# A change to a kernel

A Trainium2 kernel in raw Bass. Each change is traced through the code before it is run; then its result is given, and at the end why.

## The inputs

The reference program's inputs, by name, type and shape:

~~~text
x: float32 [1250, 1024]
src: int32 [20000]
dst: int32 [20000]
edge_type_8: int32 [20000]
L0_gnn_weight: float32 [8, 1024, 1024]
L0_gnn_root: float32 [1024, 1024]
L0_gnn_bias: float32 [1024]
L0_gnn_w_gate: float32 [2048, 1024]
L0_gnn_b_gate: float32 [1024]
L1_gnn_W: float32 [1024, 1024]
L1_gnn_b: float32 [1024]
~~~

## The kernel

This version passes the check below. Parts that the changes do not touch are left out, as marked.

~~~python
import concourse.bass as bass
from concourse import mybir
from contextlib import ExitStack
F32 = mybir.dt.float32
F32R = mybir.dt.float32r
F16 = mybir.dt.float16
BF16 = mybir.dt.bfloat16
I32 = mybir.dt.int32
U16 = mybir.dt.uint16
ALU = mybir.AluOpType
ACT = mybir.ActivationFunctionType
AXIS_X = mybir.AxisListType.X
P = 128
N, D, R, E = 1250, 1024, 8, 20000
NT = (N + P - 1) // P
NPAD = NT * P
LAST = N - (NT - 1) * P
KT = D // P
HW = 512
# ... lines 20 to 70 left out
        self.eng, self.sem, self.at = eng, sem, 0
    def link(self, ins):
        ins.then_inc(self.sem, 1)
        self.at = self.at + 1
        self.eng.wait_ge(self.sem, self.at)
def gnn_resnorm_kernel(nc, x, src, dst, edge_type, w_rel, w_root, b_root, w_gate, b_gate, w_gcn, b_gcn, out):
# ... lines 77 to 79 left out
    agg_d = dram("agg", (NPAD, HW))
# ... lines 81 to 87 left out
    with ctx:
# ... lines 89 to 110 left out
        WORK = place("WORK", [P, 7 * D], F32, "work")
# ... lines 112 to 115 left out
        xhi = XHI[:, :].rearrange("p (k n) -> p k n", k=KT)
        xlo = XLO[:, :].rearrange("p (k n) -> p k n", k=KT)
        rows_hi, rows_lo = (place(name, [P, KT * NPAD], F32, at_name)[:, :].rearrange("p (k n) -> p k n", k=KT)
                            for name, at_name in (("ROWS_HI", "xt_hi"), ("ROWS_LO", "xt_lo")))
        GCN = 2 * KT * HW
        gcn_hi = XHI[:, 0:GCN].rearrange("p (k n) -> p k n", k=KT)
        gcn_lo = XLO[:, D:D + GCN].rearrange("p (k n) -> p k n", k=KT)
        UT = GCN
        ut_hi, ut_lo = XHI[:, UT:UT + D], XLO[:, UT + D:UT + 2 * D]
        sp0_hi, sp0_lo = SPHI[:, 0:D], SPLO[:, 0:D]
        BIAS_GATE = place("BIAS_GATE", [P, D], F32, "xt_lo")
        GATE_UPPER = place("GATE_UPPER", [P, 2, D], F32, "w_hi")
        BIAS_GCN = place("BIAS_GCN", [P, D], F32, "xt_hi", 4 * NPAD * 4)
        wraw = place("WRAW", [P, 2 * KT * HW], F32, "w_lo")[:, :].rearrange("p (b k n) -> p b k n", b=2, k=KT)
        gcn_raw = place("GCNRAW", [P, GCN], F32, "xt_lo", D * 4)[:, :].rearrange("p (k n) -> p k n", k=KT)
        whi = WHI[:, :].rearrange("p (b k n) -> p b k n", b=2, k=KT)
        wlo = WLO[:, :].rearrange("p (b k n) -> p b k n", b=2, k=KT)
        hhi = WHI[:, :].rearrange("p (s n) -> p s n", s=KT)
        hlo = WLO[:, :].rearrange("p (s n) -> p s n", s=KT)
        sp_hi = SPHI[:, :].rearrange("p (r n) -> p r n", r=SLOTS)
        sp_lo = SPLO[:, :].rearrange("p (r n) -> p r n", r=SLOTS)
        HST_HI = place("HST_HI", [P, D], F32R, "stage")
        HST_LO = place("HST_LO", [P, D], F32R, "xt_hi", (UT + D) * 4)
        CIN = [place("CIN0", [P, NPAD], U16, "raw_w"), place("CIN1", [P, NPAD], U16, "stage")]
        U = WORK[:, 0:NT * HW].rearrange("p (g n) -> p g n", g=NT)
        COUNT = WORK[:, 0:NT * NPAD // 2].bitcast(U16)
        RAW2 = place("RAW2", [P, 2, HW], F32, "raw_w")
# ... lines 143 to 149 stand in the diff
        TANH_MAIN = place("TANH", [P, D], F32, "early")[:, :]
        TANH_SECOND = WORK[:, 5 * D:6 * D]
        GATE = [place("GATE", [P, D], F32, "split_hi", 4 * D)[:, :], WORK[:, 0:D]]
        TANH_ODD = WORK[:, D:2 * D]
        X1 = [place("X1", [P, D], F32, "split_lo", 4 * D)[:, :], WORK[:, 5 * D:6 * D]]
        HLAST = place("HLAST", [P, 2, D], F32R, "work")
        res = [WORK[:, (2 + b) * D:(3 + b) * D] for b in range(2)]
        result = [WORK[:, (5 + b) * D:(6 + b) * D] for b in range(2)]
        KEYHOT = place("KEYHOT", [P, 2, CHUNK, NKEY], F16, "split_hi")
        GRPHOT = place("GRPHOT", [P, 2, CHUNK, NT], F16, "split_hi", 2 * CHUNK * NKEY * 2)
        LOCHOT = place("LOCHOT", [P, 2, CHUNK, P], F16, "split_lo")
        LANEHOT = place("LANEHOT", [P, CHUNK, P], F16, "split_lo")
        SAME = place("SAME", [P, CHUNK, EPART], F16, "split_lo", 4 * KB)
        DSTHOT = place("DSTHOT", [P, HOTS, NCOL], BF16, "split_hi")
        SRCHOT = place("SRCHOT", [P, HOTS, P], BF16, "raw_w", KB)
        TALLY = place("TALLY", [P, 2, NCOL], I32, "split_hi", HOTS * NCOL * 2)
        WORTH = place("WORTH", [P, ETILES], F32, "raw_w")
        FIELDS = place("FIELDS", [P, 5, ETILES], I32, "split_lo")
        PADREC = place("PADREC", [P, ETILES, 4], I32, "split_hi")
        BEFORE = [place(f"BEFORE{b}", [P, CHUNKS, CHUNK, NT], F32, "work", b * 4 * ECOL * NT) for b in range(2)]
        EDGE_IN = place("EDGE_IN", [EROWS, 3, 2 * EPART], I32, "work", 4 * ECOL * NT)
        EDGE_F = place("EDGE_F", [EROWS, 3, 2 * EPART], F32, "work", 4 * ECOL * NT + 3 * KB)
        EDGE_LOC = place("EDGE_LOC", [EROWS, 2 * EPART], I32, "work")
        EDGE_16 = place("EDGE_16", [EROWS, 2, 2 * EPART], F16, "work", KB)
        KEY_PART = place("KEY_PART", [EPART, CHUNK, NKEY], F32, "work", 4 * ECOL * NT)
        GRP_PART = place("GRP_PART", [EPART, CHUNK, 2, NT], F32, "work", 4 * ECOL * NT + 4 * CHUNK * NKEY)
        fields_at = 8 * ECOL * NT
# ... lines 177 to 242 left out
        def sem(name):
            return ctx.enter_context(nc.semaphore(name))
# ... lines 245 to 281 left out
        src_fields = sem("src_fields")
        src_hot_ready = sem("src_hot_ready")
        cells_done = sem("cells_done")
        deg_max_ready = sem("deg_max_ready")
        deg_max_turned = sem("deg_max_turned")
        large_ready = sem("large_ready")
        cells_taken = sem("cells_taken")
        cells_added = sem("cells_added")
        count_out = sem("count_out")
        work_clear = sem("work_clear")
        rows_free = sem("rows_free")
        got = [sem(f"got{b}") for b in range(RAWS)]
        row_scaled = sem("row_scaled")
        row_added = sem("row_added")
        msg_hi = sem("msg_hi")
        msg_split = sem("msg_split")
        tri_ready = sem("tri_ready")
        tri_done = sem("tri_done")
        tri_added = sem("tri_added")
        agg_out = sem("agg_out")
        u0_in = [sem(f"u0_in{b}") for b in range(4)]
        u0_summed = sem("u0_summed")
        u0_turned = sem("u0_turned")
        u0_hi = sem("u0_hi")
        u0_split = sem("u0_split")
        upper_done = sem("upper_done")
        upper_taken = sem("upper_taken")
        bias_in = sem("bias_in")
# ... lines 310 to 315 stand in the diff
        gcn_high_done = sem("gcn_high_done")
        gcn_split = [sem(f"gcn_split{h}") for h in range(2)]
        mixed = sem("mixed")
        u_ready = sem("u_ready")
        u_turned = sem("u_turned")
        u_hi = sem("u_hi")
        u_split = sem("u_split")
        tanh_done = sem("tanh_done")
        z_done = sem("z_done")
        z_read = sem("z_read")
        x1_ready = sem("x1_ready")
        x1_turned = sem("x1_turned")
        x1_hi = sem("x1_hi")
        x1_split = sem("x1_split")
        x1_out = [sem(f"x1_out{b}") for b in range(2)]
        var_ready = sem("var_ready")
        rstd_ready = sem("rstd_ready")
        h_done = sem("h_done")
        h_hi = sem("h_hi")
        h_split = sem("h_split")
        h_out = sem("h_out")
        h_in = [sem(f"h_in{s}") for s in range(KT)]
        c_in = [sem(f"c_in{b}") for b in range(2)]
        c_high = sem("c_high")
        c_split = sem("c_split")
        conv_done = sem("conv_done")
        conv_read = sem("conv_read")
        res_in = [sem(f"res_in{b}") for b in range(2)]
# ... lines 344 to 348 left out
        dve_chain = sem("dve_chain")
        pool_chain = sem("pool_chain")
        block = ctx.enter_context(nc.Block())
        def tanh_of(t):
            if t == 1:
                return TANH_SECOND
            return TANH_ODD if t % 2 else TANH_MAIN
# ... lines 356 to 364 left out
        def gate_upper_of(t):
            if t == 1:
                return rows_hi.rearrange("p k n -> p (k n)")[:, 0:2 * D].rearrange("p (h n) -> p h n", h=2)[:, :, HW:D]
            return (X1[0] if t == 0 else GATE_UPPER[:, t % 2, :]).rearrange("p (h n) -> p h n", h=2)
# ... lines 369 to 388 left out
        def _(sp):
# ... lines 390 to 399 left out
                if t >= 2:
                    sp.wait_ge(x_turned, 2 * (t - 1))
                rows = min(P, N - t * P)
                sp.dma_start(XIN[0:rows, t % 2, :], x[t * P:t * P + rows, :]).then_inc(x_in[t % 2], 16)
            load_x(0)
            load_x(1)
            for k in range(KT):
                load_slice(0, k, w_rel[0], 0)
            for i, a in enumerate((src, dst, edge_type)):
                sp.dma_start(EDGE_IN[:, i, :], a.rearrange("(r q) -> r q", r=EROWS)).then_inc(edges_in, 16)
            load_x(2)
            load_x(3)
            for k in range(KT):
                load_slice(1, k, w_rel[1], 0)
                if 1 <= k < NT - 3:
                    load_x(3 + k)
            for h in range(2):
                for i in range(1 - h, R // 2):
                    for b in range(2):
                        weight = w_rel[bass.ds(2 * i + b, 1), :, :].rearrange("a p n -> (a p) n")
                        load_unit(2 * i + (b + h * R), b, weight, h)
            for n, (weight, h) in enumerate([(w_root, 0), (w_root, 1), (w_gate[D:2 * D], 0), (w_gate[D:2 * D], 1)]):
                load_unit(UNITS_Y + n, n % 2, weight, h)
            def load_gate_slice(b, s):
                k, h = b * (KT // 2) + s % (KT // 2), s // (KT // 2)
                sp.dma_start(wraw[:, b, s, :], w_gate[k * P:(k + 1) * P, h * HW:(h + 1) * HW]).then_inc(w_in[b][s], 16)
            root_d, gate_d, upper_d = (y_d[u * NPAD:(u + 2) * NPAD, :].rearrange("(h n) c -> n h c", h=2)
# ... lines 427 to 435 stand in the diff
                    sp.wait_ge(tri_done, 2 * NTRI)
                if t == 1:
                    sp.wait_ge(u_ready, 2)
                    sp.wait_ge(u0_turned, NT)
                if t == 2:
                    sp.wait_ge(upper_done, 2 * NT)
                for b in range(2):
                    sp.wait_ge(y_out[b], 16 * ((UNITS_Y + 4) * NT // 2 + t + 1))
                after(sp, mixed, t - 1)
                for rows, part in ((GATE[t % 2].rearrange("p (h n) -> p h n", h=2), gate_d), (gate_upper_of(t), upper_d)):
                    sp.dma_start(rows, part[bass.ds(t * P, P), :, :]).then_inc(gate_in[t % 2], 16)
            def load_rows(t):
                after(sp, mixed, t)
                rows = min(P, N - t * P)
                sp.dma_start(XROWS[0:rows, :], x[t * P:t * P + rows, :]).then_inc(rows_in, 16)
            def load_u0(t):
                after(sp, u0_summed, t - 3)
                for part, rows in ((rows_hi, agg_d[t * P:(t + 1) * P, :]),
                                   (rows_lo, y_d[(UNITS_Y * NT + t) * P:(UNITS_Y * NT + t + 1) * P, :])):
                    sp.dma_start(row_slot(part, t), rows.rearrange("p (k n) -> p k n", k=2)).then_inc(u0_in[t % 4], 16)
            for b in range(2):
                sp.wait_ge(y_out[b], 16 * (UNITS_Y + 2) * NT // 2)
            sp.wait_ge(agg_out, 16)
            for t in range(NT):
                landed((UNITS_Y + 3) * NT + max(0, t - 1) - 1)
                if t < KT:
                    load_gate_slice(0, t)
                if t > 4:
                    load_u0(t - 5)
            for t in range(NT // 2):
                sp.wait_ge(gemm_done, (UNITS_Y + 4) * NT)
                load_u0(t + NT // 2)
                load_gate_slice(1, t)
            for t in range(NT // 2, KT):
                sp.wait_ge(upper_done, 2 * (t - 2))
                load_gate_slice(1, t)
# ... lines 472 to 484 stand in the diff
                if t + 1 < NT:
                    load_gate(t + 1)
                load_rows(t)
                if t + 3 < NT:
                    load_u(t + 3)
            def load_c(d, b):
                after(sp, c_split, d - 1)
                sp.dma_start(CIN[b][:, :], count_d[:, bass.ds(d * NPAD, NPAD)]).then_inc(c_in[b], 16)
            def load_res(d, b):
                after(sp, out_ready, d - 1)
                sp.dma_start(res[b], x1_d[bass.ds(d * P, P), :]).then_inc(res_in[b], 16)
            sp.wait_ge(tanh_done, NT)
            load_c(0, 0)
            sp.wait_ge(z_done, NT)
            sp.wait_ge(z_read, NT)
            for s in range(KT):
                sp.wait_ge(h_out, 32 * (s + 1))
                sp.dma_start(hhi[:, s, :].bitcast(F32), hhi_d[s * P:(s + 1) * P, :]).then_inc(h_in[s], 16)
                sp.dma_start(hlo[:, s, :].bitcast(F32), hlo_d[s * P:(s + 1) * P, :]).then_inc(h_in[s], 16)
            load_c(1, 1)
            for b in range(2):
                sp.wait_ge(x1_out[b], 16 * NT // 2)
            sp.wait_ge(h_done, NT)
            sp.dma_start(BIAS_GCN[:, :], b_gcn.partition_broadcast(P)).then_inc(bias1_in, 16)
            for b in range(2):
                load_res(b, b)
            for i in range(1, NT // 2):
# ... lines 512 to 515 left out
        def _(pool):
# ... lines 517 to 545 left out
            def scatter_half(i, b, peeled):
                if not peeled:
                    pool.wait_ge(scattered[b], i * (16 * RING))
                col = bass.ds(i * (2 * RING) + b * RING, RING)
# ... lines 550 to 553 left out
                for j in range(RING):
                    pool.indirect_dma_start(
                        out=rec_d, out_offset=bass.IndirectOffsetOnAxis(ap=IDX[0:EPART, b, j:j + 1], axis=0),
# ... lines 557 to 583 left out
            def bias_into_sums(run):
                pool.dma_start(U[:, 0, :], b_root[run * HW:(run + 1) * HW].partition_broadcast(P)).then_inc(bias_in, 16)
# ... lines 586 to 593 left out
            for run in range(2):
# ... lines 595 to 597 left out
                for tile in range(ETILES):
# ... lines 599 to 601 left out
                    pool.indirect_dma_start(
                        out=raw[slot], out_offset=None, in_=y_d[0:(run + 1) * YROWS, :],
                        in_offset=bass.IndirectOffsetOnAxis(ap=REC[:, tile, 0:1], axis=0),
                        bounds_check=(run + 1) * YROWS - 1, oob_is_err=False).then_inc(got[slot], 16)
                if run == 0:
                    pool.wait_ge(tri_added, NTRI)
                    pool.dma_start(agg_d[0:NPAD, :].rearrange("(g p) n -> p g n", p=P), U).then_inc(agg_out, 16)
# ... lines 609 to 630 left out
        def _(pe):
# ... lines 632 to 784 left out
            def turn_u(t):
                pe.wait_ge(u_ready, t + 1)
                after(pe, u_split, t)
                for k in range(KT // 2):
                    last = pe.transpose(PM[:, 0, k * P:(k + 1) * P], USUM[:, HW + k * P:HW + (k + 1) * P], IDENT[:, :])
                last.then_inc(u_turned, 1)
            def gate(t, h):
# ... lines 792 to 798 left out
                after(pe, z_read, t if t > 2 else t - 1)
# ... lines 800 to 809 left out
            def turn_x1(t):
                pe.wait_ge(x1_ready, t + 1)
                after(pe, x1_split, t)
                for k in range(KT):
                    last = pe.transpose(PM[:, 2 + k // 4, (k % 4) * P:(k % 4 + 1) * P], X1[t % 2][:, k * P:(k + 1) * P], IDENT[:, :])
                last.then_inc(x1_turned, 1)
            def conv_in(t, h):
                if h == 0:
                    pe.wait_ge(x1_split, t + 1)
                    if t == 0:
                        pe.wait_ge(z_read, 2)
                    elif t == NT - 2:
                        pe.wait_ge(z_read, NT)
# ... lines 823 to 837 left out
            gate(0, 0)
            gate(0, 1)
            turn_u(2)
            gate(1, 0)
            gate(1, 1)
            gate(2, 0)
            turn_x1(0)
            gate(2, 1)
# ... lines 846 to 848 left out
            gate(3, 0)
            for i in range(1, NT - 3):
                turn_x1(i)
                gate(i + 2, 1)
# ... lines 853 to 855 left out
                gate(i + 3, 0)
            turn_x1(NT - 3)
            gate(NT - 1, 1)
# ... lines 859 to 919 left out
        def _(act):
# ... lines 921 to 935 left out
            def store_y(i, jt):
# ... lines 937 to 939 left out
                act.dma_start(y_d[bass.ds(q * P, P), :], STAGE[:, b, :]).then_inc(y_out[b], 16)
# ... lines 941 to 998 left out
                for s in range(start, end):
                    if s % 2 == 0:
                        tile_end(s)
                    if s > STEPS_GEMM:
                        take_upper(s - STEPS_GEMM - 1)
                        store_upper(s - STEPS_GEMM - 1)
                    for tri in tris.get(s, ()):
                        if run is None:
                            take_counts(tri)
                        else:
                            message(tri, run)
            x_high(0)
            for k in range(KT):
                if k == 2:
                    x_high(1)
                act.wait_ge(w_in[0][k], 16)
                w_high(k, whi[:, 0, :, :], wraw[:, 0, :, :])
            for jt in range(TILES_BODY - 1):
                evac(0, jt)
                store_y(0, jt)
                if jt + 2 < NT:
                    x_high(jt + 2)
                w_high_next(0, jt)
            steps(SUBSTEPS, RUN0_FROM - LEAD, COUNT_TRIS)
            act.wait_ge(sorted_in, 16)
            steps(RUN0_FROM - LEAD, RUN1_FROM - LEAD, ahead(RUN0_TRIS), 0)
            steps(RUN1_FROM - LEAD, TURN0_STEP, ahead(RUN1_TRIS), 1)
            def gcn_high(h, ks):
# ... lines 1027 to 1033 stand in the diff
                act.wait_ge(u_turned, t + 1)
                if t > 1:
                    act.wait_ge(z_done, t if t > 2 else t - 1)
                nc.scalar.activation(u_parts(t)[0], PM[:, 0, :], ACT.Copy).then_inc(u_hi, 1)
            def tanh_u(t):
                act.wait_ge(u_ready, t + 1)
                if t not in (1, 3):
                    after(act, mixed, t - 1)
                nc.scalar.activation(tanh_of(t), USUM, ACT.Tanh).then_inc(tanh_done, 1)
            def h_high(t, d0, d1):
                act.wait_ge(h_done, t + 1)
                act.wait_ge(dinv_src_ready, 2)
                for half, d_ap in ((0, d0), (1, d1)):
                    nc.scalar.activation(d_ap, PG[:, h_bank(t) + half, :], ACT.Copy, scale=DINV_SRC[:, bass.ds(t, 1)]).then_inc(h_hi, 1)
            def x1_high(t):
                act.wait_ge(x1_turned, t + 1)
                if t == 0:
                    act.wait_ge(z_done, 2)
                elif t == NT - 2:
                    act.wait_ge(z_done, NT)
                else:
                    act.wait_ge(h_done, t if t < NT - 2 else t - 1)
                for half in range(2):
                    nc.scalar.activation(x1_parts(t)[0][:, half * HW:(half + 1) * HW], PM[:, 2 + half, :], ACT.Copy).then_inc(x1_hi, 1)
                act.dma_start(x1_d[bass.ds(t * P, P), :], X1[t % 2]).then_inc(x1_out[t % 2], 16)
            def h_store(t):
                act.wait_ge(h_split, t + 1)
                act.dma_start(hhi_d[bass.ds(t * P, P), :], HST_HI[:, :].bitcast(F32)).then_inc(h_out, 16)
                act.dma_start(hlo_d[bass.ds(t * P, P), :], HST_LO[:, :].bitcast(F32)).then_inc(h_out, 16)
            def staged_h(t):
                if t == 0:
                    for b in range(2):
                        act.wait_ge(y_out[b], 16 * (UNITS_Y + 6) * NT // 2)
                after(act, h_out, t * 32)
                h_high(t, HST_HI[:, 0:HW], HST_HI[:, HW:D])
            u_high(0)
            tanh_u(0)
            steps(TURN0_STEP, STEPS_ALL - 1)
            gcn_high(0, range(EARLY))
            steps(STEPS_ALL - 1, STEPS_ALL)
            u_high(1)
            tanh_u(1)
            gcn_high(0, range(EARLY, KT))
            steps(STEPS_ALL, STEPS_ALL + 1)
# ... lines 1078 to 1085 stand in the diff
                    h_store(i - 1)
                u_high(i + 3)
                tanh_u(i + 3)
                staged_h(i)
            x1_high(NT - 3)
            h_store(NT - 4)
            x1_high(NT - 2)
            staged_h(NT - 3)
            h_store(NT - 3)
            x1_high(NT - 1)
            h_high(NT - 2, HLAST[:, 0, 0:HW], HLAST[:, 0, HW:D])
            def counts_high(d, b):
                act.wait_ge(c_in[b], (d - b) * 8 + 16)
                act.wait_ge(h_done, NT if d > 0 else NT - 1)
                if d == 0:
                    act.wait_ge(x1_out[0], 16 * NT // 2)
                after(act, conv_done, d - 1)
                nc.scalar.activation(counts_of(d, b)[0].rearrange("p (s n) -> p s n", s=NT),
                                     CIN[b][:, :].rearrange("p (n s) -> p s n", s=NT), ACT.Copy).then_inc(c_high, 1)
            counts_high(0, 0)
            h_high(NT - 1, ut_hi[:, 0:HW], ut_hi[:, HW:D])
            counts_high(1, 1)
            act.wait_ge(h_out, 32 * KT)
            for b in range(2):
                act.wait_ge(x1_out[b], 16 * NT // 2)
            def store(d, b, rows):
                act.wait_ge(out_ready, d + 1)
                if rows == P:
                    act.dma_start(out[bass.ds(d * P, P), :], result[b]).then_inc(out_done[b], 16)
# ... lines 1115 to 1125 left out
        def _(dve):
# ... lines 1127 to 1159 left out
            def edge_fields():
# ... lines 1161 to 1168 left out
                V.scalar_tensor_tensor(KEY[:, :], T_GRPF[:, :], float(R), T_TYPE, ALU.mult, ALU.add)
                V.scalar_tensor_tensor(REC[0:EPART, 0:ECOL, 0], T_TYPE, float(NPAD), T_SRC, ALU.mult, ALU.add)
                link(V.scalar_tensor_tensor(REC[0:EPART, 0:ECOL, 3], T_GRPF[:, :], 2048.0, T_SRC, ALU.mult, ALU.add))
# ... lines 1172 to 1191 left out
            def degrees():
# ... lines 1193 to 1196 left out
                link(V.tensor_scalar(T10[:, 0, :], DEG[:, :], 1.0 / PER, None, ALU.mult))
# ... lines 1198 to 1211 left out
            def group_starts():
# ... lines 1213 to 1218 left out
                link(V.scalar_tensor_tensor(CARRY[:, :, :], T10[:, 3, :].unsqueeze(1).to_broadcast([P, CHUNKS, NT]), float(PER),
                                            CARRY[:, :, :], ALU.mult, ALU.add))
# ... lines 1221 to 1224 left out
            def windows():
# ... lines 1226 to 1229 left out
                link(V.tensor_scalar(GROUP[:, 1, :], BASE_I[0:1, :], float(NT), None, ALU.mult))
                link(V.tensor_scalar(BASE_I[:, :], BASE_I[:, :], P - 1, None, ALU.bitwise_and))
                link(V.tensor_scalar(MASK[:, 1, :], BASE_I[:, :], LANE[:, 0:1], None, ALU.is_gt))
                link(V.tensor_scalar(MASK[:, 0, :], MASK[:, 1, :], -1.0, 1.0, ALU.mult, ALU.add))
# ... lines 1234 to 1245 left out
            def ranks_a(c):
# ... lines 1247 to 1250 left out
                link(V.tensor_tensor(same, same, LESS[:, :].unsqueeze(1).to_broadcast([EPART, CHUNK, EPART]), ALU.mult))
# ... lines 1252 to 1254 left out
            def shares(c):
                dve.wait_ge(looked_up, c + 1)
                V.tensor_tensor(GRP_PART[:, :, :, :], PM[0:EPART, 0, 0:2 * CHUNK * NT].rearrange("p (e a g) -> p e a g", e=CHUNK, a=2),
                                GRPHOT[0:EPART, 0, :, :].unsqueeze(2).to_broadcast([EPART, CHUNK, 2, NT]), ALU.mult)
                V.tensor_tensor(KEY_PART[:, 0:12, :].rearrange("p (b e) k -> p b (e k)", b=2), PM[0:EPART, 1:3, 0:6 * NKEY],
                                KEYHOT[0:EPART, 0, 0:12, :].rearrange("p (b e) k -> p b (e k)", b=2), ALU.mult)
                link(V.tensor_tensor(KEY_PART[:, 12:CHUNK, :].rearrange("p e k -> p (e k)"), PM[0:EPART, 3, 0:4 * NKEY],
                                     KEYHOT[0:EPART, 0, 12:CHUNK, :].rearrange("p e k -> p (e k)"), ALU.mult))
                V.tensor_reduce(FIRST[:, :], GRP_PART[:, :, :, :].rearrange("p e a g -> p e (a g)"), AXIS_X, ALU.add)
                link(V.tensor_reduce(SHARE[:, :], KEY_PART[:, :, :], AXIS_X, ALU.add))
            def positions(c):
# ... lines 1266 to 1268 left out
                link(V.tensor_scalar(O_THIRD[:, :], O_POS[:, :], 1.0, 1.0 / PER, ALU.subtract, ALU.mult))
                link(V.tensor_scalar(O_ROW[:, :], O_THIRD[:, :], ROUND, ROUND, ALU.add, ALU.subtract))
                V.tensor_copy(O_LANE[:, :], O_ROW[:, :])
                link(V.scalar_tensor_tensor(O_THIRD[:, :], O_ROW[:, :], -float(PER), O_POS[:, :], ALU.mult, ALU.add))
                V.tensor_scalar(O_TILE[:, :], O_LANE[:, :], 7, None, ALU.logical_shift_right)
                link(V.tensor_scalar(O_LANE[:, :], O_LANE[:, :], P - 1, None, ALU.bitwise_and))
                link(V.scalar_tensor_tensor(O_THIRD[:, :], O_TILE[:, :], float(PER), O_THIRD[:, :], ALU.mult, ALU.add))
                V.scalar_tensor_tensor(ADDR[:, cols], O_LANE[:, :], float(ETILES), O_THIRD[:, :], ALU.mult, ALU.add).then_inc(pos_ready, 1)
# ... lines 1277 to 1312 left out
            def clear_counts():
                link(V.memset(WORK[:, 0:NT * NPAD // 2].bitcast(I32), 0))
                for g in range(NT):
                    own = COUNT[:, g * NPAD:(g + 1) * NPAD].rearrange("p (n s) -> p n s", s=NT)[:, :, g]
                    last = V.tensor_scalar(own, IDENT[:, :], 1.0 if g % 2 else 2.0, None, ALU.mult)
                link(last)
            def count_setup():
# ... lines 1320 to 1328 left out
                link(V.scalar_tensor_tensor(t_far, t_dst, float(P), REC[:, :, 2].bitcast(F32), ALU.mult, ALU.add))
                V.tensor_scalar(WORTH[:, :], t_odd, float(HIGH_CELL - 1), 1.0, ALU.mult, ALU.add)
                link(V.tensor_tensor(t_far.rearrange("p (t e) -> p t e", e=PER), t_far.rearrange("p (t e) -> p t e", e=PER),
                                     BASE[:, :].unsqueeze(2).to_broadcast([P, NTRI, PER]), ALU.subtract))
                link(V.scalar_tensor_tensor(CELL[:, :], t_far, float(NT // 2), t_half, ALU.mult, ALU.add))
            def count_hot(tri):
                after(dve, cells_done, tri - 1)
                for e in range(PER):
                    tile = PER * tri + e
                    last = V.tensor_scalar(DSTHOT[:, tile % HOTS, :], COLS[:, :], CELL[:, tile:tile + 1], WORTH[:, tile:tile + 1],
                                           ALU.is_equal, ALU.mult)
                last.then_inc(hot_ready, 1)
            def count_add(tri):
                at = dve.value_load(GROUP[0:1, 1, tri:tri + 1], min_val=0, max_val=(NPAD - P - 1) * NT)
                dve.wait_ge(cells_taken, tri + 1)
                acc = COUNT[:, bass.ds(at, P * NT)]
# ... lines 1345 to 1349 left out
                if tri + 1 < NTRI:
                    count_hot(tri + 1)
                else:
                    count_add(tri)
            def add_row(tri, e, run):
                row, n = run * ETILES + PER * tri + e, run * NTRI + tri
                this = raw[row % RAWS]
                dve.wait_ge(got[row % RAWS], 16 * (row // RAWS + 1))
                if e == 1:
                    dve.wait_ge(row_scaled, n + 1)
                else:
                    dve.wait_ge(row_added, (PER - 1) * n + e - 1)
                V.scalar_tensor_tensor(this, this, REC[:, PER * tri + e, 1:2].bitcast(F32), raw[(row - 1) % RAWS], ALU.mult,
                                       ALU.add).then_inc(row_added, 1)
            def msg_low(tri, run):
                row, slot = run * ETILES + PER * tri + PER - 1, tri % SLOTS
                dve.wait_ge(msg_hi, run * NTRI + tri + 1)
                V.tensor_tensor(sp_lo[:, slot, :], raw[row % RAWS], sp_hi[:, slot, :].bitcast(F32),
                                ALU.subtract).then_inc(msg_split, 1)
            def first_part(tri):
                return dve.value_load(GROUP[0:1, 0, tri:tri + 1], min_val=0, max_val=NT - 2)
            def msg_add(tri, run, part, following=None):
                dve.wait_ge(tri_done, tri + (run * NTRI + 1))
                for m in range(2):
                    acc = U[:, bass.ds(part, 2), :][:, m, :]
                    last = V.scalar_tensor_tensor(acc, PM[:, tri % SLOTS, :], MASK[:, m, tri:tri + 1], acc, ALU.mult, ALU.add)
                last.then_inc(tri_added, 1)
                part = None if following is None else first_part(following)
# ... lines 1378 to 1384 stand in the diff
                part = first_part(done) if done >= 0 else None
                for e in range(2, PER):
                    add_row(tri, e, run)
                if done >= 0:
                    msg_add(done, run, part)
                msg_low(tri, run)
            def last_adds(run):
                part = first_part(NTRI - (SLOTS - 1))
                for tri in range(NTRI - (SLOTS - 1), NTRI):
                    part = msg_add(tri, run, part, tri + 1 if tri + 1 < NTRI else None)
            def u0_sum(t):
                dve.wait_ge(u0_in[t % 4], 32 * (t // 4 + 1))
                rows = row_slot(rows_hi, t)
                V.tensor_tensor(rows, rows, row_slot(rows_lo, t), ALU.add).then_inc(u0_summed, 1)
            def u0_low(t):
                dve.wait_ge(u0_hi, t + 1)
                V.tensor_tensor(turned_slot(xlo, t), PG[:, 0, :].rearrange("p (k n) -> p k n", n=P),
                                turned_slot(xhi, t).bitcast(F32), ALU.subtract).then_inc(u0_split, 1)
            def upper_gate_work(s):
                t, odd = divmod(s - (STEPS_GEMM - 7), 2)
                if 0 <= t < NT and not odd:
                    u0_sum(t)
                t, odd = divmod(s - (STEPS_GEMM - 2), 2)
                if 0 <= t < NT and not odd:
                    u0_low(t)
            def steps(start, end, tris={}, tri_step=None, messages={}, run=None):
                for s in range(start, end):
                    for tri in tris.get(s, ()):
# ... lines 1413 to 1429 left out
            def start_sums(run):
                dve.wait_ge(bias_in, run * 16 + 16)
                V.tensor_copy(U[:, 1:NT, :], U[:, 0:1, :].to_broadcast([P, NT - 1, HW])).then_inc(work_clear, 1)
                dve.wait_ge(work_clear, run + 1)
            clear_counts()
            steps(2 * SORT_TILES + 1, SETUP_STEP)
            count_setup()
            count_hot(0)
            steps(SETUP_STEP, SUMS0_STEP, COUNT_TRIS, count_step)
            for row in raw[:4]:
                V.memset(row, 0.0)
            dve.wait_ge(count_out, 16)
            for row in raw[4:]:
                last = V.memset(row, 0.0)
            last.then_inc(rows_free, 1)
            start_sums(0)
            steps(SUMS0_STEP, RUN0_FROM - LEAD)
            dve.wait_ge(dinv_ready, 1)
            even_odd = DINV[:, :].rearrange("p (a b) -> p a b", b=2)
            for b, worth in enumerate((0.5, 1.0)):
                V.tensor_scalar(DINV_SRC[:, :].rearrange("p (a b) -> p a b", b=2)[:, :, b], even_odd[:, :, b], worth, None,
                                ALU.mult).then_inc(dinv_src_ready, 1)
            dve.wait_ge(deg_max_turned, 1)
            link(V.tensor_reduce(DEG_MAX[0:1, :], PM[0:1, 3, 0:P], AXIS_X, ALU.max))
            V.tensor_scalar(LARGE[:, :], DEG_MAX[0:1, :], float(EXACT), None, ALU.is_gt).then_inc(large_ready, 1)
            steps(RUN0_FROM - LEAD, RUN0_TO, messages=ahead(RUN0_TRIS), run=0)
            last_adds(0)
            steps(RUN0_TO, ROWS1_STEP)
            V.tensor_scalar(REC[:, :, 0], REC[:, :, 0], float(YROWS), None, ALU.add).then_inc(rows_free, 1)
            steps(ROWS1_STEP, RUN1_FROM - LEAD)
# ... lines 1460 to 1472 stand in the diff
                dve.wait_ge(gcn_high_done, k + 1)
                V.tensor_tensor(gcn_lo[:, k, 0:HW], gcn_raw_of(0, slice(k, k + 1))[:, 0, :], gcn_hi[:, k, 0:HW].bitcast(F32),
                                ALU.subtract).then_inc(gcn_split[0], 1)
            def gcn_low_right(n):
                k = (n + KT // 2) % KT
                dve.wait_ge(gcn_high_done, KT + n + 1)
                V.tensor_tensor(gcn_lo[:, k, HW:D], gcn_raw[:, k, HW:D], gcn_hi[:, k, HW:D].bitcast(F32),
                                ALU.subtract).then_inc(gcn_split[1], 1)
            def u_low(t):
                high, low = u_parts(t)
                dve.wait_ge(u_hi, t + 1)
                V.tensor_tensor(low, PM[:, 0, :], high.bitcast(F32), ALU.subtract).then_inc(u_split, 1)
            def norm(y, ready, t):
                for h in range(2):
                    last = V.bn_stats(STATS[:, h, :], y[:, h * HW:(h + 1) * HW])
                link(last)
                norm_from_stats(y, ready, t)
            def norm_from_stats(y, ready, t):
                dve.sem_inc(passed_dve, 1)
                link(V.bn_aggr(MV[:, :], STATS[:, :, :].rearrange("p a b -> p (a b)")))
                V.tensor_scalar(VAR[:, :], MV[:, 1:2], EPS, None, ALU.add).then_inc(var_ready, 1)
                dve.wait_ge(rstd_ready, t + 1)
                V.tensor_scalar(y, y, MV[:, 0:1], RSTD[:, 0:1], ALU.subtract, ALU.mult).then_inc(ready, 1)
            def gate_bias(t):
                gate = GATE[t % 2]
                dve.wait_ge(gate_in[t % 2], t // 2 * 32 + 32)
                if t == 0:
                    dve.wait_ge(bias_gate_in, 16)
                halves = gate.rearrange("p (h n) -> p h n", h=2)
                link(V.tensor_tensor(halves, halves, gate_upper_of(t), ALU.add))
                link(V.tensor_tensor(gate, gate, BIAS_GATE[:, :], ALU.add))
            def make_z(t):
                bank, gate = z_bank(t), GATE[t % 2]
                dve.wait_ge(z_done, t + 1)
                V.tensor_tensor(gate[:, 0:HW], PG[:, bank, :], gate[:, 0:HW], ALU.add)
                V.tensor_tensor(gate[:, HW:D], PG[:, bank + 1, :], gate[:, HW:D], ALU.add).then_inc(z_read, 1)
            def less_rows(t):
                tanh = tanh_of(t)
# ... lines 1511 to 1524 stand in the diff
            def h_low(t, high, low):
                dve.wait_ge(h_hi, t * 2 + 2)
                sc = DINV_SRC[:, bass.ds(t, 1)]
                V.scalar_tensor_tensor(low[:, 0:HW], PG[:, h_bank(t), :], sc, high[:, 0:HW].bitcast(F32), ALU.mult, ALU.subtract)
                V.scalar_tensor_tensor(low[:, HW:D], PG[:, h_bank(t) + 1, :], sc, high[:, HW:D].bitcast(F32), ALU.mult,
                                       ALU.subtract).then_inc(h_split, 1)
            def x1_low(t):
                high, low = x1_parts(t)
                dve.wait_ge(x1_hi, t * 2 + 2)
                V.tensor_tensor(low[:, 0:HW], PM[:, 2, :], high[:, 0:HW].bitcast(F32), ALU.subtract)
# ... lines 1535 to 1543 stand in the diff
                gcn_low(k)
            u_low(1)
# ... lines 1546 to 1555 stand in the diff
                gcn_low_right(n)
            make_u(3)
            for i in range(NT - 3):
                if i == 0:
                    less_rows(1)
                    mix(1)
                    gate_bias(2)
                    make_z(2)
                    u_low(3)
                    norm(X1[1], x1_ready, 1)
                else:
                    make_z(i + 2)
                    u_low(i + 3)
                    less_rows(i + 1)
# ... lines 1570 to 1581 stand in the diff
            blend(NT - 1)
            h_low(NT - 3, HST_HI[:, :], HST_LO[:, :])
            x1_low(NT - 1)
            def counts_low(d, b):
                dve.wait_ge(c_high, d + 1)
                high, low = counts_of(d, b)
                V.tensor_tensor(low.rearrange("p (s n) -> p s n", s=NT), CIN[b][:, :].rearrange("p (n s) -> p s n", s=NT),
                                high.bitcast(F32).rearrange("p (s n) -> p s n", s=NT), ALU.subtract).then_inc(c_split, 1)
            def finish(d, b):
                y = result[b]
                if d == NT - 1:
                    finish_halves(d, b)
                    return
                dve.wait_ge(conv_done, d + 1)
                after(dve, out_done[b], (d - b) * 8)
                for h in range(2):
                    last = V.scalar_tensor_tensor(y[:, h * HW:(h + 1) * HW], PG[:, 2 * b + h, :], DINV[:, bass.ds(d, 1)],
                                                  BIAS_GCN[:, h * HW:(h + 1) * HW], ALU.mult, ALU.add)
                last.then_inc(conv_read, 1)
                dve.wait_ge(conv_read, d + 1)
                dve.wait_ge(res_in[b], (d - b) * 8 + 16)
                link(V.scalar_tensor_tensor(y, y, 0.0, res[b], ALU.max, ALU.add))
                norm(y, out_ready, d + NT)
            def finish_halves(d, b):
                y = result[b]
                after(dve, out_done[b], (d - b) * 8)
                dve.wait_ge(res_in[b], (d - b) * 8 + 16)
                for h in range(2):
                    half = y[:, h * HW:(h + 1) * HW]
                    dve.wait_ge(conv_done, d + h + 1)
                    link(V.scalar_tensor_tensor(half, PG[:, 2 * b + h, :], DINV[:, d:d + 1], BIAS_GCN[:, h * HW:(h + 1) * HW],
                                                ALU.mult, ALU.add))
# ... lines 1614 to 1652 left out
~~~

## The check

Each version is built for the chip and then run in the instruction-level simulator with its race detector on. The run must end, and the outputs must be finite and agree with the reference within bounds. A version can fail by a data race, a semaphore race, a deadlock, NaN or inf, wrong values, a read of memory that it has not written, or a refusal by the build. The simulator fills memory that was never written with NaN and refuses most reads of bytes that still belong to an earlier tile. The race detector takes semaphore waits and drains, with what follows from them, as order. Queue order serves between TensorE's matmuls and transposes, except in the row-tile case below; on another engine it does not order a compute instruction's write after an earlier compute instruction's read, whatever the distance. It also counts as data races, when nothing orders them, two engines on one PSUM bank and 32-partition quadrant, reads included; two matmuls from different row tiles of one tiling mode into one bank and quadrant; and two Pool instructions in which different Q7 cores both read or both write the same 16 partitions, the cores being counted from each operand's start partition. A wait on an engine's compute instruction covers its earlier compute instructions. Most reads of SBUF or PSUM bytes last written under another tensor's name are refused, padding included.

## Change 1, to the kernel above

~~~diff
--- before.py
+++ after.py
@@ -143,7 +143,7 @@
         RAW3 = place("RAW3", [P, 2, HW], F32, "early")
         raw = [RAW2[:, 0, :], RAW2[:, 1, :], RAW3[:, 0, :], RAW3[:, 1, :]] + [WORK[:, 5 * D + r * HW:5 * D + (r + 1) * HW] for r in range(4)]
         XIN = WORK[:, 5 * D:7 * D].rearrange("p (r n) -> p r n", r=2)
-        ROOT = WORK[:, 6 * D:7 * D]
+        ROOT, ROOT_SECOND = WORK[:, 6 * D:7 * D], WORK[:, 5 * D:6 * D]
         USUM = place("USUM", [P, D], F32, "raw_w")[:, :]
         SUMS = place("SUMS", [P, HW], F32, "onehot")[:, :]
         XROWS = place("XROWS", [P, D], F32, "records")[:, :]
@@ -310,6 +310,7 @@
         bias_gate_in = sem("bias_gate_in")
         sums0_in = sem("sums0_in")
         u_in = sem("u_in")
+        second_u_in = sem("second_u_in")
         gate_in = [sem(f"gate_in{b}") for b in range(2)]
         rows_in = sem("rows_in")
         gcn_in = [sem(f"gcn_in{c}") for c in range(4)]
@@ -427,9 +428,11 @@
                                        for u in (UNITS_Y, UNITS_Y + 2, UNITS_Y + 4))
             def load_root(t):
                 sp.dma_start(ROOT.rearrange("p (h n) -> p h n", h=2), root_d[bass.ds(t * P, P), :, :]).then_inc(u_in, 16)
+            def load_sums(t):
+                sp.dma_start(SUMS, agg_d[bass.ds(t * P, P), :]).then_inc(u_in, 16)
             def load_u(t):
                 after(sp, u_ready, t)
-                sp.dma_start(SUMS, agg_d[bass.ds(t * P, P), :]).then_inc(u_in, 16)
+                load_sums(t)
                 load_root(t)
             def load_gate(t):
                 if t == 0:
@@ -472,13 +475,17 @@
             sp.wait_ge(row_added, (PER - 1) * (2 * NTRI - 1))
             load_root(0)
             sp.wait_ge(msg_split, 2 * NTRI - 1)
+            sp.dma_start(ROOT_SECOND.rearrange("p (h n) -> p h n", h=2), root_d[P:2 * P, :, :]).then_inc(second_u_in, 16)
             sp.dma_start(USUM[:, 0:HW], agg_d[0:P, :]).then_inc(sums0_in, 16)
             sp.wait_ge(u0_summed, NT)
             sp.dma_start(BIAS_GATE[:, :], b_gate.partition_broadcast(P)).then_inc(bias_gate_in, 16)
             load_gate(0)
-            load_u(1)
+            sp.dma_start(SUMS, agg_d[P:2 * P, :]).then_inc(second_u_in, 16)
+            sp.wait_ge(u_ready, 1)
             load_rows(0)
-            load_u(2)
+            load_root(2)
+            sp.wait_ge(u_ready, 2)
+            load_sums(2)
             load_gate(1)
             load_u(3)
             for t in range(1, NT):
@@ -1027,7 +1034,7 @@
                 cols = slice(h * HW, (h + 1) * HW)
                 for k in ks:
                     if h == 1 and k == 0:
-                        act.wait_ge(z_read, 1)
+                        act.wait_ge(z_read, 2)
                     act.wait_ge(gcn_in[2 * h + k // (KT // 2)], 16)
                     nc.scalar.activation(gcn_hi[:, k, cols], gcn_raw_of(h, slice(k, k + 1))[:, 0, :], ACT.Copy).then_inc(gcn_high_done, 1)
             def u_high(t):
@@ -1078,8 +1085,8 @@
             u_high(2)
             gcn_high(1, range(KT // 2, KT))
             tanh_u(2)
+            x1_high(0)
             gcn_high(1, range(KT // 2))
-            x1_high(0)
             for i in range(NT - 3):
                 if i > 0:
                     x1_high(i)
@@ -1378,7 +1385,7 @@
                 dve.wait_ge(tri_added, tri + (run * NTRI + 1))
                 return part
             def message_step(tri, run):
-                if run == 1 and tri == 0:
+                if run == 1 and tri == 2:
                     start_sums(1)
                 add_row(tri, 1, run)
                 done = tri - (SLOTS - 1)
@@ -1460,13 +1467,17 @@
             steps(RUN1_FROM - LEAD, RUN1_TO, messages=ahead(RUN1_TRIS), run=1)
             last_adds(1)
             def make_u(t):
-                dve.wait_ge(u_in, t * 32 + 16)
+                if t == 1:
+                    dve.wait_ge(second_u_in, 32)
+                else:
+                    dve.wait_ge(u_in, 16 + max(t - 1, 0) * 32)
                 if t == 0:
                     dve.wait_ge(sums0_in, 16)
                 after(dve, u_turned, t)
                 after(dve, tanh_done, t)
-                V.tensor_tensor(USUM[:, 0:HW], USUM[:, 0:HW] if t == 0 else SUMS, ROOT[:, 0:HW], ALU.add)
-                V.tensor_tensor(USUM[:, HW:D], U[:, t, :], ROOT[:, HW:D], ALU.add).then_inc(u_ready, 1)
+                root = ROOT_SECOND if t == 1 else ROOT
+                V.tensor_tensor(USUM[:, 0:HW], USUM[:, 0:HW] if t == 0 else SUMS, root[:, 0:HW], ALU.add)
+                V.tensor_tensor(USUM[:, HW:D], U[:, t, :], root[:, HW:D], ALU.add).then_inc(u_ready, 1)
             def gcn_low(k):
                 if k == 0:
                     dve.wait_ge(upper_done, KT)
@@ -1511,14 +1522,18 @@
                 dve.wait_ge(tanh_done, t + 1)
                 dve.wait_ge(rows_in, t * 16 + 16)
                 link(V.tensor_tensor(tanh, tanh, XROWS, ALU.subtract))
-            def mix(t):
-                y, gate = X1[t % 2], GATE[t % 2]
+            def mix_gate(t):
+                gate = GATE[t % 2]
                 dve.wait_ge(z_read, t + 1)
+                link(V.tensor_tensor(gate, gate, tanh_of(t), ALU.mult))
+            def mix_rows(t):
                 after(dve, x1_turned, t - 1)
                 after(dve, x1_out[t % 2], t // 2 * 16)
-                link(V.tensor_tensor(gate, gate, tanh_of(t), ALU.mult))
-                link(V.scalar_tensor_tensor(y, XROWS, 2.0, gate, ALU.mult, ALU.add))
+                link(V.scalar_tensor_tensor(X1[t % 2], XROWS, 2.0, GATE[t % 2], ALU.mult, ALU.add))
                 dve.sem_inc(mixed, 1)
+            def mix(t):
+                mix_gate(t)
+                mix_rows(t)
             def blend(t):
                 mix(t)
                 norm(X1[t % 2], x1_ready, t)
@@ -1535,9 +1550,9 @@
                 V.tensor_tensor(low[:, HW:D], PM[:, 3, :], high[:, HW:D].bitcast(F32), ALU.subtract).then_inc(x1_split, 1)
             make_u(0)
             steps(RUN1_TO, TURN0_STEP + 1)
-            gate_bias(0)
             u_low(0)
             make_u(1)
+            gate_bias(0)
             steps(TURN0_STEP + 1, STEPS_ALL + 2)
             less_rows(0)
             for k in range(EARLY):
@@ -1546,10 +1561,11 @@
             make_u(2)
             for k in range(EARLY, KT):
                 gcn_low(k)
+            make_z(0)
+            mix(0)
+            u_low(2)
+            norm(X1[0], x1_ready, 0)
             gate_bias(1)
-            make_z(0)
-            u_low(2)
-            blend(0)
             make_z(1)
             x1_low(0)
             for n in range(KT):
@@ -1570,12 +1586,17 @@
                     blend(i + 1)
                 if i + 4 < NT:
                     make_u(i + 4)
+                else:
+                    less_rows(NT - 2)
                 h_low(i, HST_HI[:, :], HST_LO[:, :])
-                x1_low(i + 1)
-                if i + 3 < NT:
+                if i + 4 < NT:
+                    x1_low(i + 1)
                     gate_bias(i + 3)
-            less_rows(NT - 2)
-            blend(NT - 2)
+            mix_gate(NT - 2)
+            x1_low(NT - 3)
+            mix_rows(NT - 2)
+            norm(X1[NT % 2], x1_ready, NT - 2)
+            gate_bias(NT - 1)
             make_z(NT - 1)
             x1_low(NT - 2)
             less_rows(NT - 1)
~~~

### Trace

1. Hunks in order.
 - `ROOT_SECOND` names `WORK[:, 5D:6D]`.
 - `second_u_in` is a new semaphore.
 - `load_sums` is split out of `load_u`.
 - SP issues tile 1's root row early and tile 1's `SUMS` without a `u_ready` wait. It then reorders `load_root(2)` and `load_sums(2)` around explicit waits.
 - ACT's `gcn_high` wait goes from `z_read` 1 to 2, and `x1_high(0)` moves ahead of `gcn_high(1, range(KT // 2))`.
 - `start_sums(1)` moves from tri 0 to tri 2.
 - `make_u` gets new counts and a new source for t=1.
 - `mix` is split in two.
 - `gate_bias(0)`, `gate_bias(1)`, `mix(0)`, and the tail's `less_rows(8)`, `x1_low(7)`, `gate_bias(9)` move.

2. Bytes of `ROOT_SECOND`. `raw[4]` and `raw[5]` are `WORK[5D:6D]`. Is a gathered row still live there at `sp.wait_ge(msg_split, 2 * NTRI - 1)`? The constants are left out, but `REC[0:EPART, 0:ECOL, ...]` with E=20000 and chunks of 16 suggests 125 x 160. If ETILES is those 160 rounded up to a multiple of PER=3, that gives ETILES=162, NTRI=54 and 324 rows. Then the last tri is rows 321-323 (slots 1,2,3), the one before is 318-320 (slots 6,7,0), and the one before that is 315-317 (slots 3,4,5). This fits the unchanged lines exactly: ROOT (slots 6,7) is freed by `row_added`, and `USUM[:, 0:HW]` (slot 0) by `msg_split`. Slots 4 and 5 were last read by tri 106's adds and `msg_low`, which come before `msg_split` 107. ACT's read of row 317 is covered because `msg_low` waits `msg_hi`. Under that reading the load is ordered.

3. The same bytes are `TANH_SECOND` and `X1[1]`. `tanh_u(1)` waits `u_ready` 2, which the second add of `make_u(1)` raises after the last read of `ROOT_SECOND`. All are slices of `WORK`, so one tensor name holds. `U` ends at 10*512 = 5D, so there is no overlap with it.

4. Source data. `root_d` rows P:2P are covered by the earlier `y_out` waits at `(UNITS_Y + 2) * NT // 2`, and `agg_d` by `agg_out` 16. `SUMS` has no earlier reader, since `make_u(0)` reads `USUM[:, 0:HW]`. The "onehot" bytes under it were message operands, and the load still sits behind `load_gate(0)`, which waits `tri_done` 2*NTRI.

5. Counts of `u_in`. `load_root(0)` gives 16, `load_root(2)` 32, `load_sums(2)` 48, `load_u(3)` 80, and so on to `load_u(9)` at 272. The waits are 16 for t=0, 16+32=48 for t=2, 80 for t=3 and 16+256=272 for t=9. Can the 16 be met by another DMA? `load_root(2)` issues only after `u_ready` 1, when that wait has passed. `second_u_in` totals 32 and the wait is for 32, so no partial count is used.

6. Overwrites. `load_root(2)` after `u_ready` 1: ROOT's only reader until then is `make_u(0)`. `load_sums(2)` follows `u_ready` 2, raised after `make_u(1)` read `SUMS`. `load_rows(0)` still follows `u_ready` 1, so the records under XROWS are dead as far as the DVE goes. `load_gate(1)` keeps `u_ready` 2 before it fills U[0] and U[1], together with `u0_turned` and `y_out`.

7. `start_sums(1)` at tri 2. Does an add run before it? `msg_add(done)` starts at tri = SLOTS-1. `GATE[0]` and `X1[0]` lie at byte 4*D of the split regions, past slots 0 and 1, and their load waits `tri_done`; that suggests at least three slots. With three, tri 2 is the first add, and `start_sums` stands at the top of that step. Only two slots would break it, and PM's four banks do not suggest two. Row adds at tri 0 and 1 touch `raw`, not U. Whether Pool waits for `work_clear` is in left-out lines.

8. `gate_upper_of(1)` is ROWS_HI columns 512:1024 and 1536:2048, which are `gcn_hi` k=0,1 in the right half. `gate_bias(1)` now reads them after `mix(0)`. Would ACT's `gcn_high(1, 0..)` overwrite them under another name? It waits `z_read` 2, and `make_z(1)` follows `gate_bias(1)`. The earlier call covers k=4..7, at column 4608 and up. `gcn_high(0)` writes 0:512 and 1024:1536. No clash remains.

9. Deadlock around that wait. DVE: make_z(0), mix(0), u_low(2), norm(0), gate_bias(1), make_z(1), x1_low(0), gcn_low_right. ACT: u_high(2), gcn k=4..7, tanh_u(2) (mixed 1), x1_high(0), then z_read 2. `x1_high(0)` needs `x1_turned` 1 and `z_done` 2. PE reaches `turn_x1(0)` after `gate(2,0)`, which follows `u_low(2)` and make_z(0). `x1_low(0)` then has `x1_hi` 2, and make_z(1) does not depend on ACT's later work. `make_u(3)` needs `tanh_done` 3, already given. The chain advances, with the caveat that RSTD's producer and the gcn loads are left out.

10. `gate_bias(0)` after `make_u(1)`: `GATE[0]` and `X1[0]` were loaded by `load_gate(0)`, and `mix(0)` overwrites `X1[0]` only after the `link` waits of `gate_bias(0)`. `make_u(1)` needs SP's `SUMS`, which sits behind `load_gate(0)`'s waits, as the old `load_u(1)` did.

11. `mix_gate` touches only gate and tanh, after `z_read`. `mix_rows` keeps both WAR waits on X1. For t=8: `x1_turned` 7 and `x1_out[0]` 64 (tiles 0, 2, 4, 6).

12. Tail. i=5 does make_u(9), x1_low(6) and gate_bias(8). i=6 does make_z(8), u_low(9), less_rows(7), blend(7), less_rows(8) (rows_in 144, issued after mixed 8 from blend(7); tanh_done 9), then h_low(6). Next come mix_gate(8) with z_read 9, x1_low(7), mix_rows(8), norm on X1[0] and gate_bias(9). Each index occurs once, in order. `h_low(6)` needs `staged_h(6)`, behind `tanh_u(9)`, which waits mixed 8 and u_ready 10, both met. `x1_low(7)` needs `turn_x1(7)`, for which `x1_split` 7 exists. `make_z(9)` follows `gate_bias(9)`. `x1_high(8)` needs `z_done` 10, which does not depend on gate_bias.

13. PSUM. The moved DVE reads keep their handshakes: PM bank 0 by `u_split`, banks 2-3 by `x1_split`, PG by `z_read`. As the Trainium skill states, two engines on one bank and quadrant collide, reads included; no unsynchronised pair appears. No new operand kind is introduced.

14. Weighing. No fault is met in the printed lines. The riskiest access is the early `ROOT_SECOND` DMA over raw slots 4 and 5, closed by `sp.wait_ge(msg_split, 2 * NTRI - 1)`. Next is the `gcn_hi` overlap, closed by `act.wait_ge(z_read, 2)`. What remains open is SLOTS and the left-out Pool waits. The forecast is that it passes.

Verdict before the run: it passes the check (chance of passing: 83 in 100).

### Result

The version passed the check. It also gave the right result on a Trainium2 chip.

## Why change 1 passed

A near version failed with a data race:

~~~text
RaceCondition: Single-core race (core 0)
WRITE(XHI_49) without proper synchronization with prior op READ(ROWS_HI_58) which is DVE instruction #1518, but this WRITE is only synchronized with DVE instructions through #1511.
Prior Instruction I-22465 : DVE TensorTensor wait:S[gate_in1]>=32 out=[dt.float32@WORK_53_set:[[7168, 128], [1, 1024]]] in=[dt.float32@WORK_53_set:[[7168, 128], [1, 1024]], dt.float32@ROWS_HI_58_set+512:[[10240, 128], [1024, 2], [1, 512]]] op=AluOpType.add  update:S[dve_chain]++1
[cut]
~~~

From that version to this one:

~~~diff
--- before.py
+++ after.py
@@ -1035,5 +1035,5 @@
                 for k in ks:
                     if h == 1 and k == 0:
-                        act.wait_ge(z_read, 1)
+                        act.wait_ge(z_read, 2)
                     act.wait_ge(gcn_in[2 * h + k // (KT // 2)], 16)
                     nc.scalar.activation(gcn_hi[:, k, cols], gcn_raw_of(h, slice(k, k + 1))[:, 0, :], ACT.Copy).then_inc(gcn_high_done, 1)
@@ -1086,6 +1086,6 @@
             gcn_high(1, range(KT // 2, KT))
             tanh_u(2)
+            x1_high(0)
             gcn_high(1, range(KT // 2))
-            x1_high(0)
             for i in range(NT - 3):
                 if i > 0:
~~~

The place nearest to breaking is `gate_bias(1)`. `gate_upper_of(1)` reads ROWS_HI columns 512:1024 and 1536:2048. ACT's `gcn_high(1, range(KT // 2))` writes `gcn_hi`, which is XHI, at those columns for k=0 and k=1.

In the kernel before, `gate_bias(1)` stood before `make_z(0)`, so `act.wait_ge(z_read, 1)` covered its read. The change puts it after `mix(0)` and `norm`, ahead of `make_z(1)`. Only `act.wait_ge(z_read, 2)` now covers it: `make_z(1)` raises that count, and by the check's stated rule a wait on an engine's compute instruction covers its earlier compute instructions.

The near version kept the count at 1. Its message names the pair's read, DVE #1518, waiting `gate_in1` >= 32 and reading ROWS_HI at +512 with `[1024, 2], [1, 512]`: exactly `gate_bias(1)`. The write on XHI is likely `gcn_high(1, ...)` at k=0 or 1. ACT was ordered only through #1511, likely the last add of `mix(0)`, through `tanh_u(2)`'s wait on `mixed`: seven printed DVE compute instructions lead from it to `gate_bias(1)`, if `sem_inc` is not numbered.

On PE's side the wait cannot stall: `make_z(1)` needs `z_done` 2, and PE's printed order puts `gate(1, 1)` before `turn_x1(0)`.

The trace in hindsight. Step 8 decided it: it names the same columns and closes them with `z_read` 2. Step 2 has a slip: "Slots 4 and 5 were last read by tri 106's adds". On its own numbers rows 316 and 317 belong to rows 315-317, tri 105 counted from 0; tri 106 is rows 318-320. The ordering conclusion stands, since on those numbers `msg_split` 107 covers both.

Step 2's ETILES, step 7's three slots and step 9's RSTD and gcn loads rested on guesses or left-out lines. The pass settles that no race or deadlock came from them in the simulator; it does not print the constants. The `u_in` counts (48, 80, 272) and the tail's indices recount correctly.

To carry over. When a read is moved later on one engine past the instruction that raises a semaphore, recheck every other engine's wait that relied on that count before overwriting the same bytes, under another name too, and where it no longer covers the read, order the overwrite after it, for example by raising the count to the next increment that a compute instruction makes after the read.
